# A change to a kernel

A Trainium2 kernel in raw Bass. Each change is traced through the code before it is run; then its result is given, and at the end why.

## The inputs

The reference program's inputs, by name, type and shape:

~~~text
L0_attn_X: float32 [1, 1024, 256]
L0_attn_Wq: float32 [256, 256]
L0_attn_Wk: float32 [256, 64]
L0_attn_Wv: float32 [256, 64]
L0_attn_Wo: float32 [256, 256]
L0_ffn_gate_weight: float32 [16, 256]
L0_ffn_expert_bias: float32 [16]
L0_ffn_gate_proj: float32 [16, 128, 256]
L0_ffn_up_proj: float32 [16, 128, 256]
L0_ffn_down_proj: float32 [16, 256, 128]
L0_ffn_shared_gate: float32 [128, 256]
L0_ffn_shared_up: float32 [128, 256]
L0_ffn_shared_down: float32 [256, 128]
L0_c: float32 [1, 256]
L0_wmod: float32 [256, 1536]
L1_attn_Wq: bfloat16 [4, 256, 256]
L1_attn_bq: bfloat16 [4, 256]
L1_attn_Wk: bfloat16 [4, 256, 256]
L1_attn_bk: bfloat16 [4, 256]
L1_attn_Wv: bfloat16 [4, 256, 256]
L1_attn_bv: bfloat16 [4, 256]
L1_attn_Wo: bfloat16 [4, 256, 256]
L1_attn_bo: bfloat16 [4, 256]
L1_ffn_gate_w: float32 [64, 256]
L1_ffn_gate_bias: float32 [64]
L1_ffn_w1: float32 [64, 64, 256]
L1_ffn_w2: float32 [64, 256, 64]
L1_ffn_shared_up: float32 [256, 256]
L1_ffn_shared_down: float32 [256, 256]
L1_c: float32 [1, 256]
L1_wmod: float32 [256, 1536]
~~~

## The kernel

This version passes the check below. Parts that the changes do not touch are left out, as marked.

~~~python
import concourse.bass as bass
from concourse import mybir
from concourse.alu_op_type import AluOpType as ALU
from contextlib import ExitStack
import numpy as np
F32 = mybir.dt.float32
F32R = mybir.dt.float32r
BF16 = mybir.dt.bfloat16
ACT = mybir.ActivationFunctionType
AX = mybir.AxisListType
P = 128
T = 1024
D = 256
NJ = T // P
NC = D // P
HALF = 512
NH = T // HALF
BANKS = 8
EPS = 1e-5
HEADS, KV_HEADS, DH = 32, 8, 8
GQ = HEADS // KV_HEADS
# ... lines 22 to 27 left out
LAYERS = 4
class Order:
    def __init__(self, eng, sem):
        self.eng, self.sem, self.done, self.peak = eng, sem, 0, 0
    def mark(self, ins):
        ins.then_inc(self.sem, 1)
        self.done = self.done + 1
        return ins
    def settle(self):
        self.eng.wait_ge(self.sem, self.done)
    def link(self, ins):
        self.mark(ins)
        self.settle()
class Chip:
    def __init__(self, nc, ctx):
        self.nc, self.ctx = nc, ctx
        self.ps = ctx.enter_context(nc.psum_tensor("ps", [P, BANKS, HALF], F32))
        self.xT = self.sb("xT", [P, NC, T])
        self.h_hi = self.sb("h_hi", [P, NC, T], F32R)
# ... lines 47 to 53 stand in the diff
        return (ctx or self.ctx).enter_context(self.nc.sbuf_tensor(name, shape, dt))
    def sem(self, name):
        return self.ctx.enter_context(self.nc.semaphore(name))
    def warm_up(self, function):
        self.nc.scalar.activation(self.warm[:, self.warmed:self.warmed + 1], self.ident[:, 0:1], function)
        self.warmed += 1
def mod_col(chip, layer, which, c):
    return chip.mods[layer][:, which * NC + c:which * NC + c + 1]
class Modulation:
    loaded = False
    def __init__(self, nc, chip, ctx, layer, c_cols, wmod):
        n = f"mo{layer}_"
        self.nc, self.chip, self.mod, self.c_cols, self.wmod = nc, chip, chip.mods[layer], c_cols, wmod
        self.w = chip.sb(n + "w", [P, NC, 6 * D], ctx=ctx)
        self.c_in = chip.sb(n + "c", [P, NC], ctx=ctx)
        self.c_act = chip.sb(n + "ca", [P, NC], ctx=ctx)
        self.tmp = chip.sb(n + "t", [P, 3, 2, NC], ctx=ctx)
        self.w_in, self.c_done, self.act_done, self.mm_done, self.ready, self.order_sem = (
            chip.sem(n + s) for s in ("w_in", "c_in", "act", "mm", "ready", "ord"))
# ... lines 73 to 88 left out
    def columns(self, dve, bank):
        nc, tmp = self.nc, self.tmp
        order = Order(dve, self.order_sem)
# ... lines 92 to 96 left out
        order.mark(nc.vector.tensor_scalar(scales, scales, 1.0, None, ALU.add))
        order.mark(nc.vector.tensor_scalar(sign, gates, 0.0, None, ALU.is_ge))
        order.link(nc.vector.tensor_scalar(minus, gates, -1.0, None, ALU.mult))
        order.mark(nc.vector.tensor_scalar(sign, sign, 2.0, -1.0, ALU.mult, ALU.add))
        order.link(nc.vector.tensor_tensor(size, gates, minus, ALU.max))
        order.link(nc.vector.tensor_scalar(size, size, 0.25, None, ALU.max))
        nc.vector.tensor_tensor(gates, sign, size, ALU.mult).then_inc(self.ready, 1)
        dve.wait_ge(self.ready, 1)
def first_load(nc, chip, x, ident, others):
    with ExitStack() as ctx:
        xt = chip.sb("x_tok", [P, NJ, D], ctx=ctx)
        x_in = [chip.sem(f"fl_x{i}") for i in range(NH)]
        id_in, turned = (chip.sem("fl_" + s) for s in ("id", "turned"))
# ... lines 110 to 122 left out
            for half in range(NH):
                pe.wait_ge(x_in[half], 16)
                for c in range(NC):
                    for q in range(4):
                        last = nc.tensor.transpose(chip.ps[:, half * NC + c, q * P:(q + 1) * P],
                                                   xt[:, half * 4 + q, c * P:(c + 1) * P], chip.ident[:])
                    last.then_inc(turned, 1)
        @block.vector
        def _(dve):
            for half in range(NH):
                for c in range(NC):
                    dve.wait_ge(turned, half * NC + c + 1)
                    nc.vector.tensor_copy(chip.xT[:, c, half * HALF:(half + 1) * HALF],
                                          chip.ps[:, half * NC + c, :])
def norm(nc, chip, tag, layer, shift, scale, beside, mod=None):
# ... lines 138 to 150 stand in the diff
        @block.sync
        def _(sp):
            for weights in beside:
                if not weights.loaded:
                    weights.load(sp)
        @block.gpsimd
        def _(pool):
            for weights in beside:
                weights.split(pool)
        @block.tensor
        def _(pe):
            for j in range(NJ):
                for c in range(NC):
                    last = nc.tensor.transpose(chip.ps[:, j // 2, (j % 2) * D + c * P:(j % 2) * D + (c + 1) * P],
                                               chip.xT[:, c, j * P:(j + 1) * P], chip.ident[:])
                if j % 2:
                    last.then_inc(tok_ready, 1)
            if mod:
                mod.products(pe, BANKS - 1)
            for j in range(NJ):
                if mod and j == 4:
                    pe.wait_ge(mod.ready, 1)
                if j % 4 == 0:
                    pe.wait_ge(xn_act, 4 * k + j // 2 + 2)
                    pe.wait_ge(xn_dve, 4 * k + j // 2 + 2)
                for c in range(NC):
                    last = nc.tensor.transpose(chip.ps[:, 4 + (j // 4) * NC + c, (j % 4) * P:(j % 4 + 1) * P],
                                               xn[:, j, c * P:(c + 1) * P], chip.ident[:])
                if j % 4 == 3:
                    last.then_inc(back_ready, 1)
# ... lines 181 to 187 stand in the diff
                order.mark(nc.vector.bn_stats(st[:, j, :], chip.ps[:, j // 2, (j % 2) * D:(j % 2 + 1) * D]))
            order.settle()
            for j in range(NJ):
                last = order.mark(nc.vector.bn_aggr(mv[:, j, :], st[:, j, :]))
            order.settle()
            nc.vector.tensor_scalar(var[:], mv[:, :, 1], EPS, None, ALU.add).then_inc(var_ready, 1)
            dve.wait_ge(sd_ready, k + 1)
            order.link(nc.vector.reciprocal(r0[:], sd[:]))
            order.link(nc.vector.tensor_tensor(r1[:], r0[:], r0[:], ALU.mult))
            order.link(nc.vector.tensor_tensor(r1[:], r1[:], var[:], ALU.mult))
            order.link(nc.vector.tensor_scalar(r1[:], r1[:], -0.5, 1.5, ALU.mult, ALU.add))
            order.link(nc.vector.tensor_tensor(rstd[:], r0[:], r1[:], ALU.mult))
            nc.vector.scalar_tensor_tensor(nmr[:], mv[:, :, 0], -1.0, rstd[:], ALU.mult, ALU.mult)\
                .then_inc(rstd_ready, 1)
            for j in (2, 3, 6, 7):
                nc.vector.tensor_scalar(xn[:, j, :], chip.ps[:, j // 2, (j % 2) * D:(j % 2 + 1) * D],
                                        mv[:, j, 0:1], rstd[:, j:j + 1], ALU.subtract, ALU.mult)\
                    .then_inc(xn_dve, 1)
            if mod:
                mod.columns(dve, BANKS - 1)
# ... lines 208 to 218 stand in the diff
            if mod:
                mod.activate(act)
            chip.warm_up(ACT.Sqrt)
            act.wait_ge(var_ready, k + 1)
            nc.scalar.activation(sd[:], var[:], ACT.Sqrt).then_inc(sd_ready, 1)
            act.wait_ge(rstd_ready, k + 1)
            for j in (0, 1, 4, 5):
                nc.scalar.activation(xn[:, j, :], chip.ps[:, j // 2, (j % 2) * D:(j % 2 + 1) * D], ACT.Identity,
                                     bias=nmr[:, j:j + 1], scale=rstd[:, j:j + 1]).then_inc(xn_act, 1)
            if mod:
                act.wait_ge(mod.ready, 1)
# ... lines 230 to 238 stand in the diff
    for k in chunks:
        for w, m in ((w_hi, m_hi), (w_hi, m_lo), (w_lo, m_hi)):
            last = nc.tensor.matmul(pe_out, w(k), m(k), start=(i == 0), stop=(i == n - 1))
            i += 1
    return last
class Attention0Weights:
    loaded = True
    def __init__(self, nc, chip, ctx, wq, wk, wv, rep_q, rep_k, lanes):
        self.nc = nc
        self.sources = (wq, 0, D), (wk, D, D + 64), (wv, D + 64, D + 128)
        self.constants = rep_q, rep_k, lanes
        self.raw = chip.sb("ap_w", [P, NC, D + 2 * 64], ctx=ctx)
        self.wd = [chip.sb(f"ap_wd{i}", [P, NC, 5, 2, 64], F32R, ctx) for i in range(2)]
        self.wv = [chip.sb(f"ap_wv{i}", [P, NC, 64], F32R, ctx) for i in range(2)]
        self.rk = chip.sb("ap_rk", [P, KV_HEADS, P], ctx=ctx)
# ... lines 254 to 256 left out
        self.w_in, self.c_in, self.w_split, self.r_ready, self.order_sem = (
            chip.sem("ap_" + s) for s in ("w", "c", "split", "r", "sord"))
# ... lines 259 to 265 left out
    def split(self, pool, repq_r, id_r, ident):
        nc, order = self.nc, Order(pool, self.order_sem)
# ... lines 268 to 271 left out
        for k in range(NC):
            order.mark(nc.gpsimd.tensor_copy(self.wd[0][:, k], wide[k]))
        order.link(nc.gpsimd.tensor_copy(self.wv[0][:], v))
        for k in range(NC):
            order.mark(nc.gpsimd.tensor_tensor(self.wd[1][:, k], wide[k], self.wd[0][:, k].bitcast(F32),
                                               ALU.subtract))
        order.settle()
# ... lines 279 to 282 left out
        order.mark(nc.gpsimd.tensor_copy(self.rk_r[:], self.rk[:]))
        order.mark(nc.gpsimd.tensor_copy(id_r[:], ident[:]))
        order.settle()
        nc.gpsimd.tensor_copy(repq_r[:], self.rq[:]).then_inc(self.r_ready, 1)
class Attention0:
    loaded = True
    def __init__(self, nc, chip, ctx, weights_ctx, wq, wk, wv, wo, rep_q, rep_k, lanes):
        self.nc, self.chip, self.wo = nc, chip, wo
# ... lines 291 to 298 left out
        self.wo_in, self.zeroed = chip.sem("a_wo_in"), chip.sem("a_zeroed")
# ... lines 300 to 305 left out
def attention0_project(nc, chip, att):
    with ExitStack() as ctx:
        weights, qT, krep, vall = att.weights, att.qT, att.krep, att.vall
        wd, wvp, rk_r, lane = weights.wd, weights.wv, weights.rk_r, weights.lane
        hi = chip.sb("ap_hi", [P, 2, HALF], F32R, ctx)
        mm, hi_done, freed, rep_mm, v_mm, rep_a, rep_d, zeroed = (
            chip.sem("ap_" + s) for s in ("mm", "hi", "free", "rmm", "vmm", "ra", "rd", "z"))
# ... lines 313 to 323 left out
        def _(dve):
            for n, (t, half) in enumerate(JOBS):
                dve.wait_ge(hi_done, n + 1)
                nc.vector.scalar_tensor_tensor(qT[:, t, half * HALF:(half + 1) * HALF],
                                               hi[:, n % 2, :].bitcast(F32), lane[:, 0:1], chip.ps[:, n % 2, :],
                                               ALU.mult, ALU.add).then_inc(freed, 1)
# ... lines 330 to 333 left out
            for n in range(1, 2 * KV_HEADS, 2):
                dve.wait_ge(rep_mm, n + 1)
                nc.vector.tensor_scalar(krep[:, n // 2, HALF:T], chip.ps[:, 4 + n % 4, :], lane[:, 1:2], None,
                                        ALU.add).then_inc(rep_d, 1)
        @block.scalar
        def _(act):
            for n, (t, half) in enumerate(JOBS):
# ... lines 341 to 343 left out
                nc.scalar.activation(hi[:, n % 2, :], chip.ps[:, n % 2, :], ACT.Copy).then_inc(hi_done, 1)
            for n in range(0, 2 * KV_HEADS, 2):
                act.wait_ge(rep_mm, n + 1)
                nc.scalar.activation(krep[:, n // 2, 0:HALF], chip.ps[:, 4 + n % 4, :], ACT.Identity,
                                     bias=lane[:, 1:2]).then_inc(rep_a, 1)
        @block.tensor
        def _(pe):
            pe.wait_ge(weights.w_split, 1)
            for n, (t, half) in enumerate(JOBS):
                cols = slice(half * HALF, (half + 1) * HALF)
                if n >= 2:
                    pe.wait_ge(freed, n - 1)
                three_parts(chip.ps[:, n % 2, :], nc,
                            lambda k: wd[0][:, k, t, :, :], lambda k: wd[1][:, k, t, :, :],
                            lambda k: chip.h_hi[:, k, cols], lambda k: chip.h_lo[:, k, cols],
                            range(NC)).then_inc(mm, 1)
            for j in range(NJ):
                cols = slice(j * P, (j + 1) * P)
                last = three_parts(chip.ps[:, 2, j * 64:(j + 1) * 64], nc,
                                   lambda k: chip.h_hi[:, k, cols], lambda k: chip.h_lo[:, k, cols],
# ... lines 364 to 366 left out
            for n in range(2 * KV_HEADS):
                if n >= 4:
                    pe.wait_ge(rep_d if n % 2 else rep_a, (n - 4) // 2 + 1)
                nc.tensor.matmul(chip.ps[:, 4 + n % 4, :], rk_r[:, n // 2, :],
                                 qT[:, 4, (n % 2) * HALF:(n % 2 + 1) * HALF], start=True, stop=True)\
                    .then_inc(rep_mm, 1)
def attention0_core(nc, chip, att):
    ps = chip.ps
# ... lines 375 to 379 left out
    SLOTS = 4
    SCALE = float(DH) ** -0.5
    LASTG = KV_HEADS - 1
    with ExitStack() as ctx:
# ... lines 384 to 387 left out
        probs = chip.sb("ac_p", [P, SLOTS, GQ, HALF], ctx=ctx)
        ot = chip.sb("ac_ot", [P, 2, HALF], ctx=ctx)
# ... lines 390 to 393 left out
        names = ("score_mm", "exp_done", "pv_mm", "o_out", "o_turned", "o_done", "max_mm", "max_done", "m_ready",
                 "qa_mm", "qa_done", "qb_mm", "qb_done", "kk_done", "vg_done", "zeroed", "ord")
        (score_mm, exp_done, pv_mm, o_out, o_turned, o_done, max_mm, max_done, m_ready,
         qa_mm, qa_done, qb_mm, qb_done, kk_done, vg_done, zeroed, order_sem) = (
            chip.sem("ac_" + s) for s in names)
# ... lines 399 to 423 left out
        def _(pe):
            def max_block(slot, n):
                h, j, half = block_of(n)
                nc.tensor.matmul(ps[:, MAXB + n % 2, :], qa[slot][:, j * P:(j + 1) * P],
                                 kk[slot][:, h, half * HALF:(half + 1) * HALF], start=True, stop=True)\
                    .then_inc(max_mm, 1)
            def spread_q(pair, par, half):
                nc.tensor.matmul(ps[:, TRB, :], repq_r[:, par, :], qT[:, pair, half * HALF:(half + 1) * HALF],
                                 start=True, stop=True).then_inc(qa_mm, 1)
            def spread_q_max(pair, par, half):
                for q in range(4):
                    cols = slice(half * HALF + q * P, half * HALF + (q + 1) * P)
                    nc.tensor.matmul(ps[:, TRB, q * P:(q + 1) * P], repq_r[:, par, :], qT[:, pair, cols],
# ... lines 437 to 446 left out
            def values(g, par, s, part):
# ... lines 448 to 455 left out
                cols = slice(part * (HALF // 2), (part + 1) * (HALF // 2))
                for h in range(GQ):
                    last = nc.tensor.matmul(ps[h * QUAD:(h + 1) * QUAD, PVB, cols], vg[par][:, s % NJ, :],
                                            probs[:, s % SLOTS, h, cols], start=(s % NJ == 0 and part == 0),
# ... lines 460 to 481 left out
            def body(g, par, pair1, pair2):
# ... lines 483 to 492 left out
                for step in range(STEPS):
# ... lines 494 to 500 left out
                    for pair in range(2):
                        if step or not is_first(g):
                            pe.wait_ge(exp_done, g * (2 * STEPS) + (2 * step + pair - 1))
                        for h in (2 * pair, 2 * pair + 1):
                            last = nc.tensor.matmul(ps[:, h, :], kk[par][:, h, kt * P:(kt + 1) * P],
                                                    qb[par][:, qh * HALF:(qh + 1) * HALF], start=True, stop=True)
# ... lines 507 to 545 left out
        def _(act):
            def keep_q(dst, sem, done, value, half):
                act.wait_ge(sem, value)
                nc.scalar.activation(dst[:, half * HALF:(half + 1) * HALF], ps[:, TRB, :], ACT.Copy)\
                    .then_inc(done, 1)
# ... lines 551 to 556 left out
            def values_out(g, qh):
# ... lines 558 to 562 left out
                nc.scalar.activation(ot[:, qh, :], ps[:, PVB, :], ACT.Copy).then_inc(o_out, 1)
            def body(g, par, pair1, pair2):
                nxt = 1 - par
                for step in range(STEPS):
                    for pair in range(2):
                        act.wait_ge(score_mm, g * (2 * STEPS) + (2 * step + pair + 1))
                        if pair == 0 and (step >= SLOTS or not is_first(g)):
                            act.wait_ge(pv_mm, g * STEPS + (step - SLOTS + 1))
                        nc.scalar.activation(probs[:, step % SLOTS, 2 * pair:2 * pair + 2, :],
                                             ps[:, 2 * pair:2 * pair + 2, :], ACT.Exp, scale=SCALE)\
# ... lines 573 to 586 left out
        def _(dve):
            order = Order(dve, order_sem)
# ... lines 589 to 602 left out
            def outputs(g, qh):
                dve.wait_ge(o_turned, g * NH + (qh + 1))
                turned = ps[:, TRB, :].rearrange("p (q h r) -> p q h r", q=4, h=GQ)
                order.link(nc.vector.reciprocal(rinv[:], turned[:, :, :, DH]))
                cols = out[:, qh * 4:(qh + 1) * 4, bass.ds(g * (GQ * DH), GQ * DH)]
                nc.vector.tensor_tensor(cols.rearrange("p q (h d) -> p q h d", h=GQ), turned[:, :, :, 0:DH],
                                        rinv[:].unsqueeze(3).to_broadcast([P, 4, GQ, DH]), ALU.mult)\
# ... lines 610 to 618 left out
            base = order.done
            MARKS = 2 * 2 + 2
            def body(g, par, pair1, pair2):
                order.done = base if is_first(g) else g * MARKS + (base - 3)
# ... lines 623 to 660 left out
def attention0_output(nc, chip, att):
    with ExitStack() as ctx:
# ... lines 663 to 665 left out
        w_split, turned, hi_done, lo_done, mm, order_sem = (
            chip.sem("ao_" + s) for s in ("ws", "turned", "hi", "lo", "mm", "ord"))
        block = ctx.enter_context(nc.Block())
        @block.vector
        def _(dve):
            order = Order(dve, order_sem)
# ... lines 672 to 674 left out
            for i in range(NH * NC):
                half, c = i // NC, i % NC
                cols = slice(half * HALF, (half + 1) * HALF)
                dve.wait_ge(hi_done, i + 1)
                nc.vector.tensor_tensor(chip.h_lo[:, c, cols], chip.ps[:, i, :], chip.h_hi[:, c, cols].bitcast(F32),
                                        ALU.subtract).then_inc(lo_done, 1)
            for i in range(NH * NC):
                half, c = i // NC, i % NC
                cols = slice(half * HALF, (half + 1) * HALF)
                dve.wait_ge(mm, i + 1)
                nc.vector.scalar_tensor_tensor(chip.xT[:, c, cols], chip.ps[:, 4 + i, :], mod_col(chip, 0, 2, c),
                                               chip.xT[:, c, cols], ALU.mult, ALU.add)
        @block.scalar
        def _(act):
            for i in range(NH * NC):
                half, c = i // NC, i % NC
                act.wait_ge(turned, i + 1)
                nc.scalar.activation(chip.h_hi[:, c, half * HALF:(half + 1) * HALF], chip.ps[:, i, :], ACT.Copy)\
                    .then_inc(hi_done, 1)
        @block.tensor
        def _(pe):
# ... lines 696 to 702 left out
            for i in range(NH * NC):
                half, c = i // NC, i % NC
                cols = slice(half * HALF, (half + 1) * HALF)
                pe.wait_ge(lo_done, (half + 1) * NC)
                three_parts(chip.ps[:, 4 + i, :], nc,
                            lambda k: w_hi[:, k, c * P:(c + 1) * P], lambda k: w_lo[:, k, c * P:(c + 1) * P],
                            lambda k: chip.h_hi[:, k, cols], lambda k: chip.h_lo[:, k, cols],
                            range(NC)).then_inc(mm, 1)
class Router:
    loaded = False
    BANK = 6
    def __init__(self, nc, chip, ctx, tag, gate_w, gate_b, tri, n_experts, n_groups, top_groups, top_k, scaling):
        self.nc, self.chip, self.sources, E, G = nc, chip, (gate_w, gate_b, tri), n_experts, n_groups
# ... lines 716 to 718 left out
        sb = lambda name, shape, dt=F32: chip.sb(n + name, shape, dt, ctx)
        self.raw, self.hi, self.lo = sb("w", [P, NC, E]), sb("wh", [P, NC, E], F32R), sb("wl", [P, NC, E], F32R)
        self.bias, self.tri = sb("b", [P, E]), sb("tri", [P, G, G])
# ... lines 722 to 730 left out
        (self.w_in, self.b_in, self.w_split, self.split_order, self.logit_mm, self.sig_done, self.score_turned,
         self.kept, self.cw_ready, self.turned, self.ready, self.order_sem) = (
            chip.sem(n + s) for s in ("w", "b", "ws", "so", "lg", "sg", "st", "kp", "cwr", "tu", "rdy", "ord"))
    def load(self, sp):
# ... lines 735 to 737 left out
        sp.dma_start(self.bias[:], gate_b.rearrange("(a e) -> a e", a=1).to_broadcast([P, E])).then_inc(self.b_in, 16)
        sp.dma_start(self.tri[:], tri[:, 0:G, 0:G]).then_inc(self.b_in, 16)
    def split(self, pool):
        order = Order(pool, self.split_order)
        pool.wait_ge(self.w_in, 16)
        order.link(self.nc.gpsimd.tensor_copy(self.hi[:], self.raw[:]))
        self.nc.gpsimd.tensor_tensor(self.lo[:], self.raw[:], self.hi[:].bitcast(F32), ALU.subtract)\
            .then_inc(self.w_split, 1)
    def logits(self, pe):
        chip, E = self.chip, self.E
        pe.wait_ge(self.w_split, 1)
        for half in range(NH):
            cols = slice(half * HALF, (half + 1) * HALF)
            three_parts(chip.ps[0:E, self.BANK + half, :], self.nc,
                        lambda k: self.hi[:, k, :], lambda k: self.lo[:, k, :],
                        lambda k: chip.h_hi[:, k, cols], lambda k: chip.h_lo[:, k, cols],
# ... lines 754 to 768 left out
    def scores(self, act):
        for half in range(NH):
            act.wait_ge(self.logit_mm, half + 1)
            self.nc.scalar.activation(self.scoreT[:, half * HALF:(half + 1) * HALF],
                                      self.chip.ps[0:self.E, self.BANK + half, :], ACT.Sigmoid)\
                .then_inc(self.sig_done, 1)
    def choose(self, dve, between):
# ... lines 776 to 778 left out
        score, biased, bias, tri_t, gsum, gmask, gfill, cmp_a, cmp_b, masked, replaced, best, wsum, winv, cw = (
            self.score, self.biased, self.bias, self.tri, self.gsum, self.gmask, self.gfill, self.cmp_a, self.cmp_b,
            self.masked, self.replaced, self.best, self.wsum, self.winv, self.cw)
        order = Order(dve, self.order_sem)
        tt, ts = nc.vector.tensor_tensor, nc.vector.tensor_scalar
        order.mark(nc.vector.memset(cw[:].bitcast(mybir.dt.uint32), 0))
# ... lines 785 to 787 left out
        order.link(tt(biased[:], turned, bias[:].unsqueeze(1).to_broadcast([P, NJ, E]), ALU.add))
# ... lines 789 to 791 left out
        order.mark(tt(top[0][0][:], a0, a1, ALU.max))
        order.link(tt(top[0][1][:], a0, a1, ALU.min))
        for lv in range(1, len(top)):
            hi, lo = top[lv - 1][0], top[lv - 1][1]
            order.mark(tt(top[lv][2][:], hi[:, :, 0::2], hi[:, :, 1::2], ALU.min))
            order.mark(tt(top[lv][3][:], lo[:, :, 0::2], lo[:, :, 1::2], ALU.max))
            order.link(tt(top[lv][0][:], hi[:, :, 0::2], hi[:, :, 1::2], ALU.max))
            order.link(tt(top[lv][1][:], top[lv][2][:], top[lv][3][:], ALU.max))
        between()
        order.link(tt(gsum[:].rearrange("p j g -> p (j g)"), top[-1][0][:, :, 0], top[-1][1][:, :, 0], ALU.add))
# ... lines 802 to 804 left out
        order.mark(tt(cmp_a[:], other, own, ALU.is_gt))
        order.link(tt(cmp_b[:], other, own, ALU.is_ge))
        order.link(tt(cmp_b[:], cmp_b[:], tri_t[:].unsqueeze(1).to_broadcast([P, NJ, G, G]), ALU.mult))
        between()
        order.link(tt(cmp_a[:], cmp_a[:], cmp_b[:], ALU.max))
        order.link(nc.vector.tensor_reduce(gmask[:], cmp_a[:], AX.X, ALU.add))
        order.link(ts(gmask[:], gmask[:], float(top_groups), None, ALU.is_lt))
        between()
        order.link(ts(gfill[:], gmask[:], BIG, -BIG, ALU.mult, ALU.add))
        m4 = masked[:].rearrange("p j (g e) -> p (j g) e", g=G)
        wide = [P, JG, ES]
        order.link(tt(m4, b, gmask[:].rearrange("p j g -> p (j g)").unsqueeze(2).to_broadcast(wide), ALU.mult))
        order.link(tt(m4, m4, gfill[:].rearrange("p j g -> p (j g)").unsqueeze(2).to_broadcast(wide), ALU.add))
        between()
        for j in range(NJ):
            order.mark(nc.vector.max(best[:, j, :], masked[:, j, :]))
        order.settle()
        between()
        order.link(nc.vector.memset(best[:, :, top_k:8], -BIG))
        for j in range(NJ):
            order.mark(nc.vector.match_replace(replaced[:, j, :], best[:, j, :], masked[:, j, :], -BIG))
        order.settle()
# ... lines 827 to 829 left out
        order.link(tt(masked[:], masked[:], score[:], ALU.mult))
        order.link(nc.vector.tensor_reduce(wsum[:], masked[:], AX.X, ALU.add))
        order.link(ts(wsum[:], wsum[:], 1e-20, None, ALU.add))
        order.link(nc.vector.reciprocal(winv[:], wsum[:]))
        order.link(ts(winv[:], winv[:], scaling, None, ALU.mult))
        between()
        order.link(tt(masked[:], masked[:], winv[:].unsqueeze(2).to_broadcast([P, NJ, E]), ALU.mult))
# ... lines 837 to 839 left out
    def keep(self, dve):
        for half in range(NH):
            dve.wait_ge(self.turned, half + 1)
            self.nc.vector.tensor_copy(self.cwT[:, half * HALF:(half + 1) * HALF],
                                       self.chip.ps[:, self.BANK + half, :]).then_inc(self.ready, 1)
class Experts:
    loaded = False
    SLOTS = 3
    def __init__(self, nc, chip, ctx, tag, source, gated, n_plain, e2):
# ... lines 849 to 854 left out
        self.raw = [chip.sb(f"{n}raw{i}", [P, wall], ctx=ctx) for i in range(self.SLOTS)]
        self.w_hi = [chip.sb(f"{n}wh{i}", [P, wall], F32R, ctx) for i in range(self.SLOTS)]
        self.w_lo = [chip.sb(f"{n}wl{i}", [P, wall], F32R, ctx) for i in range(self.SLOTS)]
        self.pick = [chip.sb(f"{n}pk{i}", [P, P], F32R, ctx) for i in range(self.SLOTS)]
        self.e2_t = chip.sb(n + "e2", [P, 64], ctx=ctx)
        self.zero = chip.sb(n + "zero", [P, 1], ctx=ctx)
        self.w_in = [chip.sem(f"{n}win{i}") for i in range(self.SLOTS)]
        self.e2_in, self.w_split, self.down_mm, self.order_sem = (chip.sem(n + s) for s in ("e2", "ws", "dm", "po"))
        self.loops = (self.n_units - self.SLOTS) // self.SLOTS
    def first_units(self, body):
        for e in range(self.SLOTS):
            body(e, e, 0, e < self.n_plain)
    def later_units(self, eng, body):
        with eng.Fori(0, self.loops) as i:
            for u in range(self.SLOTS):
                body(i * self.SLOTS + (self.SLOTS + u), u, i + 1, False)
        for e in range(self.SLOTS * (self.loops + 1), self.n_units):
            body(e, e % self.SLOTS, e // self.SLOTS, False)
# ... lines 873 to 875 left out
    def load_unit(self, sp, e, slot, before):
        if not (isinstance(before, int) and before == 0):
            sp.wait_ge(self.w_split, e - (self.SLOTS - 1))
        sp.dma_start(self.raw[slot][:], self.source[e]).then_inc(self.w_in[slot], 16)
    def split_unit(self, pool, order, e, slot, before, plain):
        nc, n_plain = self.nc, self.n_plain
        raw, w_hi, w_lo, pick = self.raw[slot], self.w_hi[slot], self.w_lo[slot], self.pick[slot]
        order.done = e + 1 if plain else e * 2 + (1 - n_plain) if n_plain <= 1 else e * 2 - (n_plain - 1)
        if not (isinstance(before, int) and before == 0):
            pool.wait_ge(self.down_mm, e * 2 - (2 * self.SLOTS - 2))
        pool.wait_ge(self.w_in[slot], before * 16 + 16)
        def keep(dst, src, zeros):
            order.link(nc.gpsimd.tensor_tensor(dst, src, zeros, ALU.add))
# ... lines 889 to 900 left out
    def split(self, pool):
        order = Order(pool, self.order_sem)
# ... lines 903 to 905 left out
def experts(nc, chip, tag, exp, layer, router, mod=None):
    NP, cwT = exp.n_plain, router.cwT
    gated, n_units, UPS, WUP, WSLOTS, units = exp.gated, exp.n_units, exp.ups, exp.wup, exp.SLOTS, exp.units
    w_hi, w_lo, pick, w_split, down_mm = exp.w_hi, exp.w_lo, exp.pick, exp.w_split, exp.down_mm
    n = f"e{tag}_"
    with ExitStack() as ctx:
        a = chip.sb(n + "a", [P, 2, HALF], ctx=ctx)
        t = chip.sb(n + "t", [P, 2, HALF], ctx=ctx)
        hf = chip.sb(n + "hf", [P, 2, HALF], ctx=ctx)
        hh = chip.sb(n + "hh", [P, 2, HALF], F32R, ctx)
        hl = chip.sb(n + "hl", [P, 2, HALF], F32R, ctx)
        first_mm, up_mm, pick_mm, a_done, t_done, hf_done, hh_done, hl_done = (
            chip.sem(n + s) for s in ("fm", "um", "bm", "a", "t", "hf", "hh", "hl"))
# ... lines 919 to 925 left out
        def _(pool):
            for u in range(2 * NP):
# ... lines 928 to 930 left out
                nc.gpsimd.tensor_tensor(hl[:, u % 2, :], hf[:, u % 2, :], hh[:, u % 2, :].bitcast(F32), ALU.subtract)\
                    .then_inc(hl_done, 1)
            order = Order(pool, exp.order_sem)
# ... lines 934 to 940 left out
        def _(pe):
            def up(e, par, half, plain):
                cols = slice(half * HALF, (half + 1) * HALF)
                u = e * 2 + half
                now = not first(e)
                for m in range(UPS):
# ... lines 947 to 952 left out
                    three_parts(chip.ps[:, bank, :], nc,
                                lambda k: w_hi[par][:, (m * NC + k) * P:(m * NC + k + 1) * P],
                                lambda k: w_lo[par][:, (m * NC + k) * P:(m * NC + k + 1) * P],
                                lambda k: chip.h_hi[:, k, cols], lambda k: chip.h_lo[:, k, cols],
# ... lines 957 to 963 left out
                if not plain:
# ... lines 965 to 970 left out
                    nc.tensor.matmul(chip.ps[:, pick_bank(half), :], pick[par][:], cwT[:, cols],
# ... lines 972 to 993 left out
        def _(act):
            def body(e, par, before, plain):
                for half in range(2):
# ... lines 997 to 1003 left out
                    if plain:
# ... lines 1005 to 1007 left out
                        nc.scalar.activation(hf[:, half, :], (t if gated else a)[:, half, :],
                                             ACT.Copy if gated else ACT.Square).then_inc(hf_done, 1)
# ... lines 1010 to 1012 left out
                    nc.scalar.activation(hh[:, half, :], hf[:, half, :], ACT.Copy).then_inc(hh_done, 1)
# ... lines 1014 to 1021 left out
        def _(dve):
            def times_up(u, half):
                dve.wait_ge(a_done, u + 1)
                dve.wait_ge(up_mm, u + 1)
                nc.vector.tensor_tensor(t[:, half, :], a[:, half, :], chip.ps[:, 5, :], ALU.mult).then_inc(t_done, 1)
            def inner(e, half):
# ... lines 1028 to 1034 left out
                else:
                    dve.wait_ge(a_done, u + 1)
                    dve.wait_ge(pick_mm, u - (2 * NP - 1))
                    nc.vector.tensor_tensor(t[:, half, :], a[:, half, :], chip.ps[:, 6 + half, :], ALU.mult)\
# ... lines 1039 to 1041 left out
                nc.vector.tensor_tensor(hf[:, half, :], other[:, half, :], picked, ALU.mult).then_inc(hf_done, 1)
            def low(e, half):
# ... lines 1044 to 1046 left out
                nc.vector.tensor_tensor(hl[:, half, :], hf[:, half, :], hh[:, half, :].bitcast(F32), ALU.subtract)\
# ... lines 1048 to 1065 left out
            for half in range(NH):
                dve.wait_ge(down_mm, 2 * n_units - 1 + half)
                for c in range(NC):
                    cols = slice(half * HALF, (half + 1) * HALF)
                    nc.vector.scalar_tensor_tensor(chip.xT[:, c, cols], chip.ps[:, c * NH + half, :],
                                                   mod_col(chip, layer, 5, c), chip.xT[:, c, cols], ALU.mult, ALU.add)
class Attention1Weights:
    loaded = False
    SCALE = float(D) ** -0.5
    def __init__(self, nc, chip, ctx, matrices, biases):
# ... lines 1076 to 1079 left out
        self.w_in, self.wo_in, self.b_in, self.w_ready, self.order_sem = (
            chip.sem("b_" + s) for s in ("win", "woin", "bin", "wok", "sord"))
# ... lines 1082 to 1092 left out
    def split(self, pool):
        pool.wait_ge(self.w_in, 48)
        for m in (1, 0, 2):
            if m == 0:
                op = self.nc.gpsimd.tensor_scalar(self.w[:, m], self.raw[:, m], self.SCALE, None, ALU.mult)
# ... lines 1098 to 1100 left out
def attention1(nc, chip, weights):
    ps = chip.ps
# ... lines 1103 to 1107 left out
    SLOTS = 3
    with ExitStack() as ctx:
# ... lines 1110 to 1117 left out
        nm = chip.sb("b_nm", [P, SLOTS], ctx=ctx)
        rs = chip.sb("b_rs", [P, SLOTS], ctx=ctx)
        ri = chip.sb("b_ri", [P, SLOTS], ctx=ctx)
        pr = chip.sb("b_p", [P, SLOTS, T], ctx=ctx)
# ... lines 1122 to 1126 left out
        names = ("wook", "bok", "pj", "pjh", "pjl", "vm", "vh", "vl", "sm", "mx", "ex",
                 "nr", "tm", "th", "tl", "om", "oh", "ol", "fm", "fh", "fl", "ord")
        (wo_ready, b_ready, pj_mm, pj_hi, pj_lo, v_mm, v_his, v_los, s_mm, s_max, s_exp,
         s_norm, t_mm, t_hi, t_lo, o_mm, o_hi, o_lo, f_mm, f_hi, f_lo, osem) = (
            chip.sem("b_" + s) for s in names)
        block = ctx.enter_context(nc.Block())
        def halfcols(half):
            return slice(half * HALF, (half + 1) * HALF)
# ... lines 1135 to 1149 left out
        def _(pe):
# ... lines 1151 to 1155 left out
            def project(blocks):
                for n, m, c, half, bank in blocks:
                    wc = [w[:, m, k, c * P:(c + 1) * P] for k in range(NC)]
                    two_parts(ps[:, bank, :], [wc[0], wc[0], wc[1], wc[1]],
                              [x[:, k, halfcols(half)] for k in range(NC) for x in (chip.h_hi, chip.h_lo)])\
                        .then_inc(pj_mm, 1)
            def project_v(half):
                for bank in range(2):
                    for u in range(2):
                        rows = slice((half * 4 + bank * 2 + u) * P, (half * 4 + bank * 2 + u + 1) * P)
                        last = two_parts(ps[:, T_BANK + bank, u * D:(u + 1) * D],
                                         [x[:, k, rows] for k in range(NC) for x in (chip.h_hi, chip.h_lo)],
                                         [w[:, 2, 0, :], w[:, 2, 0, :], w[:, 2, 1, :], w[:, 2, 1, :]])
                    last.then_inc(v_mm, 1)
            def layer(i, last_layer):
# ... lines 1171 to 1184 left out
                def turn(j):
# ... lines 1186 to 1190 left out
                    for kt in range(NJ):
                        last = nc.tensor.transpose(ps[:, T_BANK + kt // 4, (kt % 4) * P:(kt % 4 + 1) * P],
                                                   pr[:, j % SLOTS, kt * P:(kt + 1) * P], chip.ident[:])
# ... lines 1194 to 1246 left out
            with pe.Fori(0, LAST) as i:
                layer(i, False)
            layer(LAST, True)
        @block.scalar
        def _(act):
            def take_weights(m, scale, sem):
                nc.scalar.activation(w[:, m], w_raw[:, m], ACT.Copy, scale=scale).then_inc(sem, 1)
            def keep(blocks, i):
                for n, m, c, half, bank in blocks:
                    act.wait_ge(pj_mm, i * PJ + (n + 1))
                    nc.scalar.activation(qk_hi[:, m, c, halfcols(half)], ps[:, bank, :], ACT.Identity,
                                         bias=b[:, m, c:c + 1]).then_inc(pj_hi, 1)
            def keep_v(half, i):
                for bank in range(2):
                    act.wait_ge(v_mm, i * VB + (half * 2 + bank + 1))
                    j = half * 4 + bank * 2
                    nc.scalar.activation(v_hi[:, j:j + 2, :], ps[:, T_BANK + bank, :].rearrange("p (j d) -> p j d", j=2),
                                         ACT.Copy).then_inc(v_his, 1)
            def layer(i, last_layer):
                def exps(j):
                    act.wait_ge(s_max, i * NJ + (j + 1))
                    if j >= SLOTS:
                        act.wait_ge(t_mm, i * NJ + (j - SLOTS + 1))
                    u = j % SLOTS
                    nc.scalar.activation(pr[:, u, :], ps[:, score_banks(j), :], ACT.Exp,
                                         bias=nm[:, u:u + 1], accum_out=rs[:, u:u + 1]).then_inc(s_exp, 1)
                def keep_turned(j):
                    act.wait_ge(t_mm, i * NJ + (j + 1))
                    nc.scalar.activation(pt_hi[:, :, j * P:(j + 1) * P],
                                         ps[:, T_BANK:T_BANK + 2, :].rearrange("p b (k q) -> p (b k) q", q=P),
                                         ACT.Copy).then_inc(t_hi, 1)
                def keep_values(half, c):
                    if half + c == 0:
                        act.wait_ge(b_ready, i * 2 + 2)
                    act.wait_ge(o_mm, i * OB + (half * NC + c + 1))
                    nc.scalar.activation(a_hi[:, c, halfcols(half)], ps[:, O_BANK + c, :], ACT.Identity,
                                         bias=b[:, 2, c:c + 1]).then_inc(o_hi, 1)
                def keep_h(half):
                    for c in range(NC):
                        act.wait_ge(f_mm, i * OB + (half * NC + c + 1))
                        nc.scalar.activation(chip.h_hi[:, c, halfcols(half)], ps[:, SECOND + c, :], ACT.Identity,
                                             bias=b[:, 3, c:c + 1]).then_inc(f_hi, 1)
                keep(K_SECOND, i)
# ... lines 1290 to 1298 stand in the diff
                    if j in (3, 4, 5) and not last_layer:
                        act.wait_ge(v_mm, i * VB + VB)
                        act.wait_ge(w_in, i * 48 + 96)
                        take_weights(j - 3, SCALE if j == 3 else 1.0, w_ready)
                    if j >= NJ - 2:
                        keep_values(0, j - (NJ - 2))
                keep_turned(NJ - 2)
                if not last_layer:
                    keep_h(0)
                keep_turned(NJ - 1)
                if not last_layer:
                    act.wait_ge(b_ready, i * 2 + 3)
                    keep(K_FIRST, i + 1)
                keep_values(1, 0)
                keep_values(1, 1)
                if not last_layer:
# ... lines 1315 to 1322 left out
            with act.Fori(0, LAST) as i:
                layer(i, False)
            layer(LAST, True)
        @block.vector
        def _(dve):
            order = Order(dve, osem)
            MARKS = NJ
            def low(dst, psum, bias, hi, sem):
                nc.vector.scalar_tensor_tensor(dst, psum, bias, hi.bitcast(F32), ALU.add, ALU.subtract)\
                    .then_inc(sem, 1)
# ... lines 1333 to 1335 left out
                    low(qk_lo[:, m, c, halfcols(half)], ps[:, bank, :], b[:, m, c:c + 1],
                        qk_hi[:, m, c, halfcols(half)], pj_lo)
            def keep_v(half, i):
                for bank in range(2):
                    dve.wait_ge(v_his, i * VB + (half * 2 + bank + 1))
                    j = half * 4 + bank * 2
                    nc.vector.tensor_tensor(v_lo[:, j:j + 2, :], ps[:, T_BANK + bank, :].rearrange("p (j d) -> p j d", j=2),
                                            v_hi[:, j:j + 2, :].bitcast(F32), ALU.subtract).then_inc(v_los, 1)
            def take_biases(m, i):
                nc.vector.tensor_copy(b[:, m:m + 2, :], b_all[:, m:m + 2, i, :]).then_inc(b_ready, 1)
                dve.wait_ge(b_ready, i * 2 + (1 if m == 0 else 2))
            def layer(i, last_layer):
                order.done = i * MARKS + base
                def maxima(j):
                    dve.wait_ge(s_mm, i * NJ + (j + 1))
# ... lines 1351 to 1360 stand in the diff
                    dve.wait_ge(t_hi, i * NJ + (j + 1))
                    cols = slice(j * P, (j + 1) * P)
                    nc.vector.tensor_tensor(pt_lo[:, :, cols],
                                            ps[:, T_BANK:T_BANK + 2, :].rearrange("p b (k q) -> p (b k) q", q=P),
                                            pt_hi[:, :, cols].bitcast(F32), ALU.subtract).then_inc(t_lo, 1)
                def low_values(half, c):
                    dve.wait_ge(o_hi, i * OB + (half * NC + c + 1))
                    low(a_lo[:, c, halfcols(half)], ps[:, O_BANK + c, :], b[:, 2, c:c + 1],
                        a_hi[:, c, halfcols(half)], o_lo)
                def low_h(half):
                    for c in range(NC):
                        dve.wait_ge(f_hi, i * OB + (half * NC + c + 1))
                        low(chip.h_lo[:, c, halfcols(half)], ps[:, SECOND + c, :], b[:, 3, c:c + 1],
                            chip.h_hi[:, c, halfcols(half)], f_lo)
                def residual(half):
                    for c in range(NC):
                        dve.wait_ge(f_mm, i * OB + (half * NC + c + 1))
                        nc.vector.scalar_tensor_tensor(chip.xT[:, c, halfcols(half)], ps[:, SECOND + c, :],
                                                       mod_col(chip, 1, 2, c), chip.xT[:, c, halfcols(half)],
                                                       ALU.mult, ALU.add).then_inc(f_lo, 1)
                keep(K_SECOND, i)
                keep(Q_SECOND, i)
                take_biases(2, i)
                if not last_layer:
                    take_biases(0, i + 1)
# ... lines 1386 to 1397 stand in the diff
                    for c in range(NC):
                        order.mark(nc.vector.tensor_scalar(chip.xT[:, c, :], chip.xT[:, c, :], gb[:, c:c + 1], None,
                                                           ALU.add))
                    order.settle()
                low_values(0, 1)
                low_turned(NJ - 2)
                if last_layer:
                    residual(0)
                else:
                    low_h(0)
                low_turned(NJ - 1)
                if not last_layer:
                    keep(K_FIRST, i + 1)
                low_values(1, 0)
                low_values(1, 1)
# ... lines 1413 to 1421 left out
            order.mark(nc.vector.tensor_scalar(b_all[:, 0], b_raw[:, 0], SCALE, None, ALU.mult))
# ... lines 1423 to 1427 left out
            base = order.done
            with dve.Fori(0, LAST) as i:
                layer(i, False)
            layer(LAST, True)
def store(nc, chip, out):
    with ExitStack() as ctx:
        o = chip.sb("s_o", [P, NJ, D], ctx=ctx)
        turned, kept, stored = (chip.sem("s_" + s) for s in ("turned", "kept", "stored"))
        block = ctx.enter_context(nc.Block())
        dst = out.rearrange("a (j p) d -> p (a j) d", p=P)
# ... lines 1438 to 1452 left out
        def _(sp):
            for b in range(2):
                sp.wait_ge(kept, 2 * b + 2)
                sp.dma_start(dst[:, 4 * b:4 * b + 4, :], o[:, 4 * b:4 * b + 4, :]).then_inc(stored, 16)
# ... lines 1457 to 1461 left out
        chip = Chip(nc, ctx)
# ... lines 1463 to 1518 left out
def kernel(**inputs):
# ... lines 1520 to 1522 left out
    cols = lambda v: v.reshape(NC, P).T
    bias = lambda v: v.reshape(LAYERS, NC, P).transpose(0, 2, 1)
    args = {
        "x": a["L0_attn_X"], "c0": cols(a["L0_c"]), "wmod0": a["L0_wmod"],
# ... lines 1527 to 1530 left out
        "c1": cols(a["L1_c"]), "wmod1": a["L1_wmod"],
        "wq1": a["L1_attn_Wq"], "bq1": bias(a["L1_attn_bq"]), "wk1": a["L1_attn_Wk"], "bk1": bias(a["L1_attn_bk"]),
        "wv1": a["L1_attn_Wv"], "bv1": bias(a["L1_attn_bv"]), "wo1": a["L1_attn_Wo"], "bo1": bias(a["L1_attn_bo"]),
# ... lines 1534 to 1545 left out
~~~

## The check

Each version is built for the chip and then run in the instruction-level simulator with its race detector on. The run must end, and the outputs must be finite and agree with the reference within bounds. A version can fail by a data race, a semaphore race, a deadlock, NaN or inf, wrong values, a read of memory that it has not written, or a refusal by the build. The simulator fills memory that was never written with NaN and refuses most reads of bytes that still belong to an earlier tile. The race detector takes semaphore waits and drains, with what follows from them, as order. Queue order serves between TensorE's matmuls and transposes, except in the row-tile case below; on another engine it does not order a compute instruction's write after an earlier compute instruction's read, whatever the distance. It also counts as data races, when nothing orders them, two engines on one PSUM bank and 32-partition quadrant, reads included; two matmuls from different row tiles of one tiling mode into one bank and quadrant; and two Pool instructions in which different Q7 cores both read or both write the same 16 partitions, the cores being counted from each operand's start partition. A wait on an engine's compute instruction covers its earlier compute instructions. Most reads of SBUF or PSUM bytes last written under another tensor's name are refused, padding included.

## Change 1, to the kernel above

~~~diff
--- before.py
+++ after.py
@@ -47,7 +47,7 @@
         self.h_lo = self.sb("h_lo", [P, NC, T], F32R)
         self.ident = self.sb("ident", [P, P])
         self.mods = [self.sb(f"mod{i}", [P, 12]) for i in range(2)]
-        self.norm_sems = [self.sem("ln_" + s) for s in ("tok", "var", "sd", "rstd", "xna", "xnd", "back", "hi", "ord")]
+        self.norm_sems = [self.sem("ln_" + s) for s in ("tok", "var", "sd", "rstd", "xna", "xnd", "back", "hi", "hf", "ord")]
         self.norms = 0
         self.warm, self.warmed = self.sb("warm", [P, 16]), 0
     def sb(self, name, shape, dt=F32, ctx=None):
@@ -138,13 +138,13 @@
     n = f"ln{tag}_"
     with ExitStack() as ctx:
         xn = chip.sb(n + "xn", [P, NJ, D], ctx=ctx)
-        hf = chip.sb(n + "hf", [P, 2, HALF], ctx=ctx)
+        hf = chip.sb(n + "hf", [P, NH * NC, HALF], ctx=ctx)
         st = chip.sb(n + "st", [P, NJ, 6], ctx=ctx)
         mv = chip.sb(n + "mv", [P, NJ, 2], ctx=ctx)
         var, sd, r0, r1 = (chip.sb(n + s, [P, NJ], ctx=ctx) for s in ("var", "sd", "r0", "r1"))
         rstd = chip.sb(n + "rs", [P, NJ], ctx=ctx)
         nmr = chip.sb(n + "nm", [P, NJ], ctx=ctx)
-        tok_ready, var_ready, sd_ready, rstd_ready, xn_act, xn_dve, back_ready, hi_ready, order_sem = chip.norm_sems
+        tok_ready, var_ready, sd_ready, rstd_ready, xn_act, xn_dve, back_ready, hi_ready, hf_ready, order_sem = chip.norm_sems
         k = chip.norms
         chip.norms += 1
         block = ctx.enter_context(nc.Block())
@@ -181,7 +181,7 @@
         @block.vector
         def _(dve):
             order = Order(dve, order_sem)
-            order.done = k * (2 * NJ + 5 + NH * NC)
+            order.done = k * (2 * NJ + 5)
             for j in range(NJ):
                 if j % 2 == 0:
                     dve.wait_ge(tok_ready, 4 * k + j // 2 + 1)
@@ -208,11 +208,15 @@
             for i in range(NH * NC):
                 half, c = i // NC, i % NC
                 cols = slice(half * HALF, (half + 1) * HALF)
-                dve.wait_ge(hi_ready, 4 * k + i + 1)
-                order.link(nc.vector.tensor_scalar(hf[:, i % 2, :], chip.ps[:, 4 + i, :],
-                                                   mod_col(chip, layer, scale, c), mod_col(chip, layer, shift, c),
-                                                   ALU.mult, ALU.add))
-                nc.vector.tensor_tensor(chip.h_lo[:, c, cols], hf[:, i % 2, :],
+                if i % 2 == 0:
+                    dve.wait_ge(back_ready, 2 * k + half + 1)
+                    nc.vector.tensor_scalar(hf[:, i + 1, :], chip.ps[:, 4 + i + 1, :],
+                                            mod_col(chip, layer, scale, 1), mod_col(chip, layer, shift, 1),
+                                            ALU.mult, ALU.add).then_inc(hf_ready, 1)
+                else:
+                    dve.wait_ge(hf_ready, 2 * k + half + 1)
+                dve.wait_ge(hi_ready, 6 * k + 3 * half + 2 + c)
+                nc.vector.tensor_tensor(chip.h_lo[:, c, cols], hf[:, i, :],
                                         chip.h_hi[:, c, cols].bitcast(F32), ALU.subtract)
         @block.scalar
         def _(act):
@@ -230,9 +234,15 @@
             for i in range(NH * NC):
                 half, c = i // NC, i % NC
                 act.wait_ge(back_ready, 2 * k + half + 1)
-                nc.scalar.activation(chip.h_hi[:, c, half * HALF:(half + 1) * HALF], chip.ps[:, 4 + i, :],
-                                     ACT.Identity, bias=mod_col(chip, layer, shift, c),
-                                     scale=mod_col(chip, layer, scale, c)).then_inc(hi_ready, 1)
+                if i % 2 == 0:
+                    nc.scalar.activation(hf[:, i, :], chip.ps[:, 4 + i, :], ACT.Identity,
+                                         bias=mod_col(chip, layer, shift, 0), scale=mod_col(chip, layer, scale, 0))\
+                        .then_inc(hi_ready, 1)
+                    act.wait_ge(hi_ready, 6 * k + 3 * half + 1)
+                else:
+                    act.wait_ge(hf_ready, 2 * k + half + 1)
+                nc.scalar.activation(chip.h_hi[:, c, half * HALF:(half + 1) * HALF], hf[:, i, :], ACT.Copy)\
+                    .then_inc(hi_ready, 1)
 def three_parts(pe_out, nc, w_hi, w_lo, m_hi, m_lo, chunks, last_inc=None):
     n = 3 * len(chunks)
     i = 0
@@ -1290,9 +1300,9 @@
                 keep(Q_SECOND, i)
                 keep_v(1, i)
                 for j in range(NJ):
-                    exps(j)
                     if j >= 2:
                         keep_turned(j - 2)
+                    exps(j)
                     if j == 2:
                         act.wait_ge(wo_in, i * 16 + 16)
                         take_weights(3, 1.0, wo_ready)
@@ -1351,10 +1361,13 @@
                     u = j % SLOTS
                     nc.vector.tensor_reduce(nm[:, u:u + 1], ps[:, score_banks(j), :], AX.XY, ALU.max, negate=True)\
                         .then_inc(s_max, 1)
-                def normalise(j):
+                def invert(j):
                     dve.wait_ge(s_exp, i * NJ + (j + 1))
                     u = j % SLOTS
-                    order.link(nc.vector.reciprocal(ri[:, u:u + 1], rs[:, u:u + 1]))
+                    order.mark(nc.vector.reciprocal(ri[:, u:u + 1], rs[:, u:u + 1]))
+                def normalise(j):
+                    u = j % SLOTS
+                    order.settle()
                     nc.vector.tensor_scalar(pr[:, u, :], pr[:, u, :], ri[:, u:u + 1], None, ALU.mult)\
                         .then_inc(s_norm, 1)
                 def low_turned(j):
@@ -1386,12 +1399,14 @@
                 keep_v(1, i)
                 maxima(0)
                 for j in range(1, NJ):
+                    invert(j - 1)
                     maxima(j)
                     normalise(j - 1)
                     if j >= 2:
                         low_turned(j - 2)
                     if j == NJ - 2:
                         low_values(0, 0)
+                invert(NJ - 1)
                 normalise(NJ - 1)
                 if last_layer:
                     order.link(nc.vector.tensor_tensor(gb[:], b[:, 3, :], chip.mods[1][:, 2 * NC:3 * NC], ALU.mult))
~~~

### Trace

1. The diff, hunk by hunk.
- `norm_sems` gains "hf", making ten names.
- `hf` grows from `[P, 2, HALF]` to `[P, NH * NC, HALF]`, 4 KiB to 8 KiB per partition. The unpack gains `hf_ready`.
- `order.done` in `norm` drops its `NH * NC` term.
- The DVE tail of `norm` reads PSUM banks 5 and 7 only and writes hf slots 1 and 3. It then forms all four `h_lo` pieces.
- The ACT tail reads banks 4 and 6 into hf slots 0 and 2. It copies all four slots to `h_hi`. `hi_ready` now counts 6 per norm.
- `attention1` ACT: `keep_turned(j - 2)` moves ahead of `exps(j)`.
- `attention1` DVE: `normalise` splits into `invert` (s_exp wait, reciprocal, mark) and `normalise` (settle, scale). `invert(j - 1)` goes before `maxima(j)`, and `invert(NJ - 1)` follows the loop.

2. Names and counts. The tuple holds tok, var, sd, rstd, xna, xnd, back, hi, hf, ord; the unpack lists ten names in that order. One semaphore is added. The total cannot be formed exactly, but the printed constructors give under 200. The hf growth is small and the sum for `norm` cannot be formed.

3. Does `order.done = k * (2 * NJ + 5)` match? Marks per norm are 8 `bn_stats`, 8 `bn_aggr` and five links (reciprocal, three on r1, one on rstd), so 21. The four removed links were the `NH * NC` term. `mod.columns` uses its own Order. The second norm starts at 21, which is what the semaphore holds.

4. `hi_ready`, norm k. ACT i=0: Identity gives 6k+1, wait 6k+1, Copy gives 6k+2. i=1: wait `hf_ready` 2k+1, Copy gives 6k+3. i=2: Identity gives 6k+4, wait 6k+3+1, Copy gives 6k+5. i=3: Copy gives 6k+6. DVE waits `6 * k + 3 * half + 2 + c`: 6k+2, 6k+3, 6k+5, 6k+6, each being the copy of its own piece. Only ACT increments it, in order. With k=1 the base is 6, as left by norm 0.

5. `hf_ready`. DVE increments at i=0 and i=2, giving 2k+1 and 2k+2. Both DVE (odd i) and ACT (odd i) wait for 2k+half+1. Could they cross-block? At i=0 DVE issues the slot 1 write before it waits on `hi_ready`, and ACT needs only `back_ready` for slot 0. At i=2 DVE first needs 6k+3, which ACT reaches with slot 1 in hand. No cycle.

6. Read-after-write on hf. ACT reads slot 0 after its own wait on 6k+1, and slot 1 after `hf_ready`. DVE reads slot 0 after 6k+2, which covers ACT's earlier instruction. It reads slot 1 after its own `hf_ready` wait. Each slot is written once per norm, so no write follows a read within the block. All four slots are written in full, 512 columns, before any read.

7. PSUM banks. PE writes bank `4 + (j // 4) * NC + c`: half 0 fills 4 and 5, half 1 fills 6 and 7. DVE used to be ordered through `hi_ready`; now it has `dve.wait_ge(back_ready, 2 * k + half + 1)` at even i, before bank 5 or 7. `back_ready` rises at j=3 and j=7. ACT holds banks 4 and 6, DVE 5 and 7. While DVE reads bank 5, PE may write 6 and 7, and ACT may still read banks 0 and 2. The Trainium skill's PSUM page makes collision a matter of bank and quadrant, so different banks are clean. Bank 7 also serves `mod`; PE waits `mod.ready` before j=4, and both readers of the modulation columns wait for it too.

8. Operands and values. The odd slots hard-code `mod_col(..., 1)`, and i+1 is 1 or 3, so c=1. The even ones use column 0, c=0. `h_hi` is the F32R rounding of hf and `h_lo` the remainder of the same hf, so the split is consistent. ACT Identity with [P,1] scale and bias computes scale*x+bias, as before.

9. `attention1` order counts. `invert` marks once; between it and `normalise` stands only `maxima`, which does not touch `order`. So `settle` waits for exactly that reciprocal. Eight marks per looped layer match `MARKS = NJ`. The pr read in `normalise` is covered by the `s_exp` wait in `invert`.

10. Does the early reciprocal overwrite `ri[:, u]` still read by `normalise(j - 4)`? DVE queue order does not settle a write after a read. At j=4, `invert(3)` writes slot 0, last read by `normalise(0)`. Iteration 3 ran `low_turned(1)`, waiting `t_hi` 2; that comes from `keep_turned(1)`, from `turn(1)`, which consumes pr after normalise(1). ACT's exps(3), awaited by `invert(3)`, also follows `t_mm` 1. `invert(7)` writes slot 1 after `low_turned(5)`, covering normalise(4). Next layer, slots 0, 1, 2 last belonged to j=6, 7, 5; `low_turned(7)` covers them.

11. nm and rs. `maxima(3)` rewrites nm slot 0, read by exps(0); `invert(0)` had waited for it. exps(3) rewrites rs slot 0, read by the reciprocal of `invert(0)`; the `t_mm` wait follows `s_norm` 1. The earlier `invert` only strengthens this.

12. Can the two reorderings deadlock? ACT now runs exps 0, exps 1, turned 0, exps 2. `keep_turned(0)` needs turn 0, hence normalise 0, hence exps 0 and maxima 1. DVE at j=1: invert 0 (exps 0), maxima 1, normalise 0, none needing exps 2. Middle trip j=4: `keep_turned(2)` needs normalise 2, which is at DVE j=3 after invert 2 and maxima 3. exps 2 is ahead on ACT. Turn 2 also needs T_BANK freed by `low_turned(1)`, at j=3 after normalise 2; `keep_turned(1)` ran before exps 3. Last trip: `keep_turned(5)` before exps 7 needs normalise 5 at DVE j=6, then low_turned 4, both free of exps 7.

13. The PE side of step 12 is left out. A cycle would need PE to place something needing exps(m+2) before turn(m). If scores alternate over two bank sets, that something would be scores(m+4). Even scores(m+3) would need only exps(m+1), which still precedes `keep_turned(m)`. No printed line shows such a lookahead.

14. `keep_turned` writes `pt_hi` and reads T_BANK behind the same `t_mm` wait. DVE's `low_turned` reads T_BANK only after `t_hi`, so its read stays behind that of `keep_turned`. `keep_values(0, ...)` keeps its place after both calls.

15. Weighing. The `norm` counts close, every hf slot has a completion wait, and the softmax split keeps its waits. The riskiest new access is the DVE read of banks 5 and 7, closed by the new `back_ready` wait. The remaining doubt is the unprinted PE order behind the ACT swap. The forecast is a pass.

Verdict before the run: it passes the check (chance of passing: 87 in 100).

### Result

The version passed the check.

## Why change 1 passed

A near version failed with a data race:

~~~text
PsumBankConflict: PSUM bank conflict (core 0): DVE READ(ps) and the earlier Activation READ(ps) both use PSUM bank 5, partitions 0-31, and nothing orders them: the earlier instruction is Activation instruction #10 and engine DVE is only synchronized with Activation instructions through #9.
Prior Instruction I-280 : ACT Activation wait:S[ln_back]>=1 out=[dt.float32r@h_hi_set+1024:[[2048, 128], [1, 512]]] in=[dt.float32@ps_set+2560:[[4096, 128], [1, 512]], dt.float32@mod0_set+1:[[12, 128], [1, 1]], dt.float32@mod0_set+3:[[12, 128], [1, 1]], 0] func=ActivationFunctionType.Identity  update:S[ln_hi]++1
[cut]
~~~

From that version to this one (the hunks that bear on the fault; 3 others are left out):

~~~diff
--- before.py
+++ after.py
@@ -209,10 +209,12 @@
                 half, c = i // NC, i % NC
                 cols = slice(half * HALF, (half + 1) * HALF)
-                if i % 2:
+                if i % 2 == 0:
                     dve.wait_ge(back_ready, 2 * k + half + 1)
-                    order.link(nc.vector.tensor_scalar(hf[:, i, :], chip.ps[:, 4 + i, :],
-                                                       mod_col(chip, layer, scale, c), mod_col(chip, layer, shift, c),
-                                                       ALU.mult, ALU.add))
-                dve.wait_ge(hi_ready, 6 * k + (2, 3, 5, 6)[i])
+                    nc.vector.tensor_scalar(hf[:, i + 1, :], chip.ps[:, 4 + i + 1, :],
+                                            mod_col(chip, layer, scale, 1), mod_col(chip, layer, shift, 1),
+                                            ALU.mult, ALU.add).then_inc(hf_ready, 1)
+                else:
+                    dve.wait_ge(hf_ready, 2 * k + half + 1)
+                dve.wait_ge(hi_ready, 6 * k + 3 * half + 2 + c)
                 nc.vector.tensor_tensor(chip.h_lo[:, c, cols], hf[:, i, :],
                                         chip.h_hi[:, c, cols].bitcast(F32), ALU.subtract)
@@ -233,8 +235,13 @@
                 half, c = i // NC, i % NC
                 act.wait_ge(back_ready, 2 * k + half + 1)
-                dests = [chip.h_hi[:, c, half * HALF:(half + 1) * HALF]] + ([] if i % 2 else [hf[:, i, :]])
-                for dst in dests:
-                    nc.scalar.activation(dst, chip.ps[:, 4 + i, :], ACT.Identity, bias=mod_col(chip, layer, shift, c),
-                                         scale=mod_col(chip, layer, scale, c)).then_inc(hi_ready, 1)
+                if i % 2 == 0:
+                    nc.scalar.activation(hf[:, i, :], chip.ps[:, 4 + i, :], ACT.Identity,
+                                         bias=mod_col(chip, layer, shift, 0), scale=mod_col(chip, layer, scale, 0))\
+                        .then_inc(hi_ready, 1)
+                    act.wait_ge(hi_ready, 6 * k + 3 * half + 1)
+                else:
+                    act.wait_ge(hf_ready, 2 * k + half + 1)
+                nc.scalar.activation(chip.h_hi[:, c, half * HALF:(half + 1) * HALF], hf[:, i, :], ACT.Copy)\
+                    .then_inc(hi_ready, 1)
 def three_parts(pe_out, nc, w_hi, w_lo, m_hi, m_lo, chunks, last_inc=None):
     n = 3 * len(chunks)
~~~

The easiest place to break is the tail of `norm`, where ACT and DVE both work from the turned tokens in PSUM.

Now each bank has one reader. ACT reads `chip.ps[:, 4 + i, :]` only at even i (banks 4 and 6). DVE reads `chip.ps[:, 4 + i + 1, :]` only at even i (banks 5 and 7), after `dve.wait_ge(back_ready, 2 * k + half + 1)`. For the odd pieces ACT takes `hf[:, i, :]` from SBUF after `act.wait_ge(hf_ready, 2 * k + half + 1)`.

The near version let ACT read `chip.ps[:, 4 + i, :]` at odd i too, while DVE read that bank after `back_ready` and, from its i=0 trip, a `hi_ready` wait of 6k+2 that stops short of ACT's bank 5 read. Its message names PSUM offset 2560, which is bank 5 at 512 columns each. It says DVE was synchronized with Activation only through #9, and the bank 5 read is #10.

In the kernel before the change both engines also read bank 5, but `dve.wait_ge(hi_ready, 4 * k + i + 1)` put DVE behind the ACT read. The rule that two engines on one bank and quadrant need order, reads included, is in the message and the Trainium skill's PSUM page.

In `attention1` the printed lines show each settle meeting its own reciprocal. The PE score waits behind the ACT swap are left out, and the run completed.

The trace in hindsight. The forecast was right. Step 7 decided it: one reading engine per bank.

Step 7 has one false clause, "ACT may still read banks 0 and 2". Once `back_ready` reaches 2k+1, PE has passed `pe.wait_ge(xn_act, 4 * k + j // 2 + 2)` at j=0, so ACT's reads for j=0 and 1, both in bank 0, are complete. Only bank 2 (j=4, 5) can remain. The verdict does not depend on it.

The other counts hold: 21 marks per norm, `hi_ready` 6k+2, 6k+3, 6k+5, 6k+6, and 8 marks per looped layer.

Steps 10 and 11 lean on the unprinted PE wait before `turn`. Step 13 supposed the score lookahead. The pass settles the doubt about a deadlock in the simulator.

To carry over. When a change replaces a wait on another engine's PSUM read by a wait on the producer alone, check that the other engine no longer reads that bank and quadrant, or that some wait still orders the two reads.
